# A change to a kernel

A Trainium2 kernel in raw Bass. Each change is traced through the code before it is run; then its result is given, and at the end why.

## The inputs

From the reference program:

~~~python
kernel_name = 'mk_gnn_resnorm_d4_gnn_r32_1283e8'
~~~

The reference program's inputs, by name, type and shape:

~~~text
x: float32 [50000, 128]
src: int32 [25000]
dst: int32 [25000]
edge_attr_16: float32 [25000, 16]
edge_type_8: int32 [25000]
edge_weight: float32 [25000]
edge_weight1: float32 [25000, 1]
L0_gnn_Wl0: float32 [128, 128]
L0_gnn_bl0: float32 [128]
L0_gnn_Wr0: float32 [128, 128]
L0_gnn_Wl1: float32 [128, 128]
L0_gnn_bl1: float32 [128]
L0_gnn_Wr1: float32 [128, 128]
L0_gnn_Wl2: float32 [128, 128]
L0_gnn_bl2: float32 [128]
L0_gnn_Wr2: float32 [128, 128]
L1_gnn_bond_W: float32 [16, 128]
L1_gnn_bond_b: float32 [128]
L1_gnn_eps: float32 [1]
L1_gnn_W1: float32 [128, 256]
L1_gnn_b1: float32 [256]
L1_gnn_W2: float32 [256, 128]
L1_gnn_b2: float32 [128]
L2_gnn_t: float32 [128]
L2_gnn_W1: float32 [128, 128]
L2_gnn_b1: float32 [128]
L2_gnn_g1: float32 [128]
L2_gnn_be1: float32 [128]
L2_gnn_W2: float32 [128, 128]
L2_gnn_b2: float32 [128]
L2_gnn_g2: float32 [128]
L2_gnn_be2: float32 [128]
L2_gnn_Wt: float32 [128, 128]
L2_gnn_bt: float32 [128]
L3_gnn_W1: float32 [8, 128, 128]
L3_gnn_loop_w1: float32 [128, 128]
L3_gnn_b1: float32 [128]
L3_gnn_W2: float32 [8, 128, 128]
L3_gnn_loop_w2: float32 [128, 128]
L3_gnn_b2: float32 [128]
~~~

## The kernel

This version passes the check below. Parts that the changes do not touch are left out, as marked.

~~~python
from contextlib import ExitStack
import concourse.bass as bass
from concourse import mybir
F32 = mybir.dt.float32
F16 = mybir.dt.float16
I32 = mybir.dt.int32
U16 = mybir.dt.uint16
ALU = mybir.AluOpType
ACT = mybir.ActivationFunctionType
AX = mybir.AxisListType
P = 128
N, E, D = 50000, 25000, 128
TILES = -(-E // P)
LAST = E - (TILES - 1) * P
BATCH = 7
BATCHES = TILES // BATCH
RING = 4
HALF = 512
PAIR = 2 * HALF
ROWS = HALF // P
LW = 3
NPAIR = -(-N // PAIR)
NHALF = 2 * NPAIR
BLOCKS = PAIR // P
TOP = N - PAIR
EVERY = 3
GROUP = 2
MORE = 2
REL = 8
DE = 16
HT = TILES // 2
GROUPS = -(-TILES // GROUP)
TURNS = BATCHES // RING
EPS = 1e-5
assert TILES % BATCH == 0 and BATCHES % RING == 0 and TILES % 2 == 0
SAGE, GIN, GCN, RGCN = "sage", "gin", "gcn", "rgcn"
class Round:
    def __init__(self, kind, layer, source, out, res=None, relu=False, norm=False):
        self.kind, self.layer, self.source, self.out = kind, layer, source, out
# ... lines 40 to 43 left out
class StepSemaphores:
    PAIRS = ("loaded", "put", "feature_stored", "residual", "scaled_stored", "dinv_loaded")
    NAMES = ("taken", "high", "low", "every", "out", "feature", "rows", "rows_copied", "turned", "turn_copied", "agg",
             "bn", "var", "std", "rstd", "moved", "normed", "copied", "turned_edges", "masked_done", "masked_used",
             "hidden_made", "hidden_done", "scaled", "emb_done", "emb_used", "gelu_done", "weighed_edges",
             "gain_step", "gained", "bn2", "var2", "std2", "rstd2", "moved2", "normed2", "sum_made")
    def __init__(self, shared, totals, part, rel):
# ... lines 51 to 57 left out
        self.loaded, self.stored = pair("loaded", 16 * NPAIR), pair("put", 16 * NPAIR)
        self.batch_in = one("taken", 0 if rel else BATCHES + gin)
        self.hi_done = one("high", (1 + rel) * BATCHES)
        self.lo_done = one("low", (1 + rel) * BATCHES)
        self.every_ready = one("every", NHALF)
        self.out_done = one("out", NHALF)
        self.feature_done = one("feature", NHALF)
        self.rows_done = one("rows", NHALF)
# ... lines 66 to 68 left out
        self.agg_done = one("agg", NHALF, rows and not rel)
        self.feature_stored = pair("feature_stored", 16 * NPAIR, not last)
        self.scaled_stored = pair("scaled_stored", 16 * NPAIR, gin)
        self.scaled = one("scaled", NPAIR, gin or part == 4)
        self.dinv_loaded = pair("dinv_loaded", 16 * NPAIR, gcn)
        self.gain_step, self.gained = one("gain_step", NPAIR, gcn), one("gained", NPAIR, gcn)
        self.bn2, self.var2, self.std2 = one("bn2", NPAIR, two), one("var2", NPAIR, two), one("std2", NPAIR, two)
        self.rstd2, self.moved2, self.normed2 = one("rstd2", NPAIR, two), one("moved2", NPAIR, two), one("normed2", NPAIR, two)
# ... lines 77 to 79 left out
        self.emb_done = one("emb_done", 2 * BATCHES + 2, gin)
        self.emb_used = one("emb_used", 2 * BATCHES + 4, gin)
        self.gelu_done = one("gelu_done", BATCHES + 1, gin)
        self.weighed = one("weighed_edges", BATCHES + 1, gin)
        self.res_loaded = pair("residual", 16 * NPAIR, last and part != 4)
        self.bn_done = one("bn", NHALF, last)
        self.var_done = one("var", NPAIR, last)
        self.std_done = one("std", NPAIR, last)
        self.rstd_done = one("rstd", NPAIR, last)
        self.moved = one("moved", NPAIR, last)
        self.normed = one("normed", NPAIR, last)
        self.copied = one("copied", BATCHES, rel)
        self.et_done = one("turned_edges", 2 * (BATCHES + 1), rel)
        self.masked_done = one("masked_done", 2 * REL * BATCHES, rel)
        self.masked_used = one("masked_used", REL * (2 * BATCHES + 1), rel)
class RoundSemaphores:
    def __init__(self, weights_in, weights_before, oh_ready, oh_used):
        self.weights_in, self.weights_before = weights_in, weights_before
        self.oh_ready, self.oh_used = oh_ready, oh_used
ROUNDS = [
    Round(SAGE, 0, "x", "s1", relu=True),
    Round(SAGE, 1, "s1", "s2", relu=True),
    Round(SAGE, 2, "s2", "x1", res="x", norm=True),
# ... lines 103 to 109 left out
def part_of(rd):
    return {(SAGE, 0): 0, (SAGE, 1): 1, (SAGE, 2): 2, (RGCN, 1): 0, (RGCN, 2): 2, (GIN, 0): 3, (GCN, 1): 4, (GCN, 2): 5}[rd.kind, rd.layer]
def build_gnn(nc, A, out_ap, rounds=ROUNDS):
    ctx = ExitStack()
    with ctx:
# ... lines 115 to 118 left out
        def sem(name):
            return ctx.enter_context(nc.semaphore(name))
        def flat(ap):
            return ap.rearrange("p a d -> p (a d)")
        dram = {"x": A["x"], "out": out_ap}
        feature = [nc.dram_tensor(f"feature{k}", (NHALF, P, HALF), F32, kind="Internal").ap() for k in range(2)]
        list2_dram = nc.dram_tensor("list2_scratch", (NHALF + 1, LW), U16, kind="Internal").ap()
        for name in ("s1", "s2", "x1", "x2", "x3"):
            dram[name] = nc.dram_tensor(f"node_{name}", (N, D), F32, kind="Internal").ap()
        type_dram = nc.dram_tensor("type_scratch", (BATCHES, BATCH * P), F16, kind="Internal").ap()
        dinv_dram = nc.dram_tensor("dinv_scratch", (NHALF, HALF), F32, kind="Internal").ap()
        raw = sb("raw", [P, RING * BATCH, D])
        msg = sb("msg", [P, TILES, 2 * D], F16)
        edge_v = sb("edge_v", [P, BATCH, D])
        attr_now = sb("attr_now", [P, P])
# ... lines 134 to 137 left out
        type_in = sb("type_in", [P, RING, BATCH * P], F16)
# ... lines 139 to 163 left out
        bond = sb("bond", [P, BATCH, D])
# ... lines 165 to 174 left out
        odd_i = agg_t[:, 1, 0:2 * NPAIR + 2].bitcast(I32)
# ... lines 176 to 189 left out
        before, diag = (edge_v[:, k, :] for k in range(2))
# ... lines 191 to 194 left out
        tile_no, odd_f = flat(v[:, 2:4, :])[:, 0:TILES], flat(v[:, 4:6, :])[:, 0:2 * NPAIR + 2]
# ... lines 196 to 221 left out
        QUARTERS = ((0, 4), (4, BATCH))
# ... lines 223 to 234 left out
        pads_set = sem("pads_set")
        edges_in = sem("edges_in")
        iotas = sem("iotas")
        dve_prep = sem("dve_prep")
        prep_to_pe = sem("prep_to_pe")
        pe_prep = sem("pe_prep")
        rows_ready = sem("rows_ready")
        rows_stored = sem("rows_stored")
        dinv_turned, dinv_copied, dinv_stored = sem("dinv_turned"), sem("dinv_copied"), sem("dinv_stored")
        lists_in = sem("lists_in")
        types_ready = sem("types_ready")
        types_stored = sem("types_stored")
        inv_ready = sem("inv_ready")
        passed = sem("passed")
        gathered = [sem(f"gathered{q}") for q in range(RING)]
        deg_ready, deg_root = sem("deg_ready"), sem("deg_root")
        const_pe, const_used, constants = sem("const_pe"), sem("const_used"), sem("constants")
        constants_of = {3: 1, 4: 2, 5: 3}
        per_batch = [BATCH + (rd.kind in (GIN, RGCN)) for rd in rounds]
        landed_before = [TURNS * sum(per_batch[:r]) for r in range(len(rounds))]
        def round_weights(rd):
            def rep(name):
                return A[name].partition_broadcast(P)
            if rd.kind == GIN:
                out = [(w[:, q, :], A["L1_gnn_W1"][:, q * D:(q + 1) * D]) for q in range(2)]
# ... lines 260 to 268 stand in the diff
                out = [(w[:, 0, :], A[f"L2_gnn_W{k}"]), (bias[:, :], rep(f"L2_gnn_b{k}")),
                       (gain[:, :], rep(f"L2_gnn_g{k}")), (shift[:, :], rep(f"L2_gnn_be{k}"))]
                if k == 1:
                    out += [(w[:, 1, :], A["L2_gnn_Wt"]), (t_col[:, :], A["L2_gnn_t"].rearrange("(p o) -> p o", o=1)),
                            (bt[:, :], rep("L2_gnn_bt"))]
                return out
            k = rd.layer
            return [(w[:, 0:REL, :], A[f"L3_gnn_W{k}"].rearrange("r i o -> i r o")),
                    (w[:, REL, :], A[f"L3_gnn_loop_w{k}"]), (bias[:, 0:1], A[f"L3_gnn_b{k}"].rearrange("(p o) -> p o", o=1))]
        sage_weights = [(w[:, j, :], A[f"L0_gnn_{name}"]) for j, name in enumerate(
# ... lines 279 to 284 stand in the diff
        S = [StepSemaphores(shared, totals, part_of(rd), rd.kind == RGCN) for rd in rounds]
        weights_in = sem("weights_in")
        weights_of = [16 * len(round_weights(rd)) if rd.kind != SAGE else 0 for rd in rounds]
        R = [RoundSemaphores(weights_in, sum(weights_of[:r]), sem(f"oh_ready{r}"), sem(f"oh_used{r}"))
# ... lines 289 to 294 stand in the diff
            return nc.values_load_multi_w_load_instructions(
                entries, engines=[kind], min_val=0, max_val=(1 << 16) - 1,
                skip_runtime_bounds_check_because="unsigned entries that the setup computes and clamps")[1]
        def batch_range(e0, e1):
            return e0.with_bounds(min_val=0, max_val=BATCHES), e1.with_bounds(min_val=0, max_val=BATCHES)
        def items_of(t0, i0, i1):
            return t0.with_bounds(min_val=0, max_val=TILES - EVERY), i0, i1
        def tile_of(t0, i0, i, j):
            return (t0 + (i - i0) * GROUP + (EVERY + j)).with_bounds(min_val=0, max_val=TILES - 1)
        def ring_place(i, j):
            return ((i % MORE) * GROUP + (2 * EVERY + j)).with_bounds(
                min_val=2 * EVERY, max_val=2 * EVERY + MORE * GROUP - 1)
        def each_batch(eng, e0, e1, body):
            with eng.If(e0 < e1):
                with eng.Fori(e0, e1) as e:
                    body(e.with_bounds(min_val=0, max_val=BATCHES - 1))
        def wait_apart(eng, semaphore, value):
            if isinstance(semaphore, Counted):
                semaphore, value = semaphore.semaphore, value + semaphore.base
            eng.wait_ge(semaphore, value)
            eng.sem_inc(passed, 1)
# ... lines 316 to 318 left out
        def half_of(it, a):
            return (0 if isinstance(it, int) and it == NPAIR - 1 else it * (-PAIR) + TOP) + a * HALF
# ... lines 321 to 330 left out
        def wait(eng, counted, value):
            if not isinstance(value, int) or value > 0:
                eng.wait_ge(counted.semaphore, value + counted.base)
        def run_steps(eng, step, end=NPAIR - 1, begin=2, extra=1):
            for it in range(begin):
                step(it)
            with eng.Fori(begin, end) as it:
                step(it)
            for it in range(end, NPAIR + extra):
                step(it)
        def all_stored(eng, r):
            for counted_ in S[r].stored + (S[r].scaled_stored if rounds[r].kind == GIN else []):
                wait(eng, counted_, 16 * NPAIR)
        def pair_list(eng, kind, row):
            i0, t0, e0, i1, t1, e1, i2 = unsigned(lists2[0:1, bass.ds(row * LW, 2 * LW + 1)], kind)
            return batch_range(e0, e1), (items_of(t0, i0, i1), items_of(t1, i1, i2))
        def single_list(eng, kind, row):
            i0, t0, e0, i1 = unsigned(lists2[0:1, bass.ds(row * LW, LW + 1)], kind)
            return items_of(t0, i0, i1)
        def wide_list(eng, kind, row):
            i0, t0, e0, i1, t1, same_e, i2, t2, e1 = unsigned(lists2[0:1, bass.ds(row * LW, 3 * LW)], kind)
            return batch_range(e0, e1), (items_of(t0, i0, i1), items_of(t1, i1, i2))
        def batch_list(eng, kind, it):
            e0, i0, t0, e1 = unsigned(lists2[0:1, bass.ds((it * 2 + 2) * LW + 2, LW + 1)], kind)
            return batch_range(e0, e1)
        def early_batches(eng, kind, body):
            (end,) = unsigned(lists2[0:1, LW + 2:LW + 3], kind)
            end = end.with_bounds(min_val=1, max_val=BATCHES)
            with eng.Fori(0, end) as e:
                body(e.with_bounds(min_val=0, max_val=BATCHES - 1))
            return end
        block = ctx.enter_context(nc.Block())
        @block.sync
        def _(sp):
            sp.wait_ge(pads_set, 1)
            for name, buf in edge_arrays:
                sp.dma_start(buf[:, :], A[name]).then_inc(edges_in, 16)
            flat_dst = A["dst_flat"]
            sp.dma_start(dst_rows[:, 0, :], flat_dst[0:HT * P].rearrange("(p e) -> p e", e=P)).then_inc(edges_in, 16)
# ... lines 370 to 380 left out
            def sage(r, rd, k):
                q = S[r]
                features = feature[0 if k != 2 or rd.kind == RGCN else 1]
                source_rows, res_rows = dram["x" if k in (1, 2) else rd.source], dram[rd.res or "x"]
                def load(it, a):
                    if not exists(it):
                        return
                    wait(sp, q.out_done if k else q.turned, it * 2 + (a - 1))
# ... lines 389 to 392 left out
                    if k >= 4:
                        wait(sp, q.feature_done, it * 2 + (a - 1))
                        sp.dma_start(dinv_row[:, a, :], dinv_dram[bass.ds(it * 2 + a, 1), :].partition_broadcast(P)
# ... lines 396 to 404 left out
                def store_scaled(it):
                    if not exists(it):
                        return
                    for a in range(2):
                        if isinstance(it, int) and it == NPAIR - 1:
                            wait(sp, q.scaled_stored[a], 16 * it)
                    wait(sp, q.scaled, it + 1)
                    for a in range(2):
                        sp.dma_start(half_rows(dram["s1"], it, a), half_buf(u, a)).then_inc(q.scaled_stored[a].semaphore, 16)
                def store_feature(it, a):
# ... lines 415 to 423 stand in the diff
                    wait(sp, q.rows_copied, it * 2 + (a + 1))
                    sp.dma_start(half_rows(dram[f"s{k + 1}"], it, a), half_buf(o, a)).then_inc(q.stored[a].semaphore, 16)
# ... lines 426 to 431 stand in the diff
                    wait(sp, q.scaled if k == 4 else q.normed2 if k == 5 else q.normed, it + 1)
                    for a in range(2):
                        sp.dma_start(half_rows(dram[rd.out], it, a), half_buf(o, a)).then_inc(q.stored[a].semaphore, 16)
                def step(it):
                    load(it + 1, 0)
                    if k == 3:
# ... lines 438 to 453 left out
                    elif k == 1:
# ... lines 455 to 460 left out
                    elif k == 1:
                        store_feature(it, 1)
                        store_table(it, 0)
                    else:
                        store_rows(it - 1)
                if k >= 4:
# ... lines 467 to 472 stand in the diff
                run_steps(sp, step, NPAIR - 2, begin=3 if k >= 4 else 2, extra=2 if k >= 4 else 1)
                if k == 3:
                    store_scaled(NPAIR - 1)
                if k < 2:
                    for a in range(2):
                        wait(sp, q.feature_stored[a], 16 * NPAIR)
            for dst_ap, src_ap in sage_weights:
                sp.dma_start(dst_ap, src_ap).then_inc(sage_weights_in, 16)
            for r, rd in enumerate(rounds):
                s = R[r]
                if r:
                    all_stored(sp, r - 1)
# ... lines 485 to 492 stand in the diff
        def _(pool):
            nc.gpsimd.iota(col_i[:, :], pattern=[[1, ROWS], [ROWS, P]], base=0, channel_multiplier=0).then_inc(iotas, 1)
            nc.gpsimd.iota(lane_i[:, :], pattern=[[1, 2 * P]], base=0, channel_multiplier=0).then_inc(iotas, 1)
            nc.gpsimd.iota(odd_i[:, :], pattern=[[2, NPAIR + 1], [0, 2]], base=-1, channel_multiplier=0).then_inc(iotas, 1)
            nc.gpsimd.iota(row_i[:, :], pattern=[[0, 1]], base=0, channel_multiplier=1).then_inc(iotas, 1)
            nc.gpsimd.iota(base_i[:, :], pattern=[[-PAIR, NPAIR], [HALF, 2]], base=TOP,
                           channel_multiplier=0).then_inc(iotas, 1)
            pool.wait_ge(edges_in, 16 * edge_loads)
            def gather_batch(r, src_d, e):
                for j in range(BATCH):
                    t = e * BATCH + j
                    nc.gpsimd.indirect_dma_start(
                        out=raw[:, (e % RING) * BATCH + j, :], out_offset=None, in_=src_d,
                        in_offset=bass.IndirectOffsetOnAxis(ap=src_i[:, t:t + 1], axis=0),
# ... lines 507 to 515 stand in the diff
                    if e >= RING:
                        wait(pool, q.emb_used, 2 * (e - RING + 1) + 2)
                    gather_batch(r, src_d, e)
                def hand_over(e):
                    if e < BATCHES:
                        pool.wait_ge(gathered[e % RING], 16 * (per_batch[r] * (e // RING + 1) + landed_before[r]))
                    pool.sem_inc(q.batch_in.semaphore, 1)
                def weigh(e):
                    wait(pool, q.gelu_done, e + 1)
                    at = min(e, BATCHES - 1) * BATCH
# ... lines 526 to 532 stand in the diff
                for e in range(BATCHES + 1):
                    weigh(e)
                    if e + 1 < BATCHES:
                        attributes(e + 1)
                    if e + 2 < BATCHES:
                        gather(e + 2)
                    if e < BATCHES:
                        hand_over(e + 1)
            def sage(r, src_d, rel, weight):
                q = S[r]
                if rel:
                    pool.wait_ge(types_stored, 16)
                def hand_over(e):
                    slot = e % RING
                    pool.wait_ge(gathered[slot], 16 * (per_batch[r] * (e // RING + 1) + landed_before[r]))
                    if rel:
                        wait(pool, q.et_done, 2 * e + 2)
                        nc.gpsimd.tensor_copy(edge_v[:, :, :], raw[:, slot * BATCH:(slot + 1) * BATCH, :]
                                              ).then_inc(q.copied.semaphore, 1)
                        return
                    if e == 0 and r == 0:
                        pool.wait_ge(inv_ready, 1)
                    mine = raw[:, slot * BATCH:(slot + 1) * BATCH, :]
                    share = weight[:, e * BATCH:(e + 1) * BATCH].unsqueeze(2).to_broadcast([P, BATCH, D])
                    nc.gpsimd.tensor_tensor(mine, mine, share, ALU.mult).then_inc(q.batch_in.semaphore, 1)
                for e in range(BATCHES):
                    if e >= RING:
                        wait(pool, q.copied if rel else q.lo_done, e - RING + 1)
                    gather_batch(r, src_d, e)
                    if rel:
                        if e >= RING:
# ... lines 564 to 582 stand in the diff
            PT = mybir.EngineType.Activation
            act.wait_ge(lists_in, 16)
            act.wait_ge(sage_weights_in, 16 * len(sage_weights))
            def sage(r, k, rel):
                q = S[r]
                def gelu(e):
                    wait_apart(act, q.emb_used, 2 * e + 4)
                    nc.scalar.activation(flat(edge_v[:, :, :]), flat(edge_v[:, :, :]), ACT.Gelu
                                         ).then_inc(q.gelu_done.semaphore, 1)
                def batch(e):
                    if k == 3:
                        wait_apart(act, q.weighed, e + 1)
                        nc.scalar.activation(msg[:, bass.ds(e * BATCH, BATCH), 0:D], edge_v[:, :, :], ACT.Copy
# ... lines 596 to 598 left out
                    if not rel:
                        wait_apart(act, q.batch_in, e + 1)
                    if rel:
                        for part, (j0, j1) in enumerate(QUARTERS):
                            wait_apart(act, q.masked_used, e * (2 * REL) + (REL * (part + 2)))
                            nc.scalar.activation(
                                msg[:, bass.ds(e * BATCH + j0, j1 - j0), 0:D],
# ... lines 606 to 608 left out
                    nc.scalar.activation(msg[:, bass.ds(e * BATCH, BATCH), 0:D],
                                         raw[:, bass.ds((e % RING) * BATCH, BATCH), :], ACT.Copy).then_inc(q.hi_done.semaphore, 1)
                def batches(it):
                    if exists(it + 1):
                        each_batch(act, *batch_list(act, PT, it), batch)
                def turn_copy(it, a):
# ... lines 615 to 617 left out
                    wait(act, q.out_done, it * 2 + (a - 1))
                    nc.scalar.activation(h_t[:, a, :], p_tr[:, :], ACT.Copy).then_inc(q.turn_copied.semaphore, 1)
                def sums_out(it, a):
                    if not exists(it):
                        return
                    wait(act, q.out_done, it * 2 + (a + 1))
                    wait(act, q.hidden_made, it * 4 + (2 * a - 2))
                    nc.scalar.activation(agg_t[:, a, :], p_agg[:, a, :], ACT.Copy).then_inc(q.feature_done.semaphore, 1)
                def hidden(it, a):
                    if not exists(it):
                        return
                    wait(act, q.rows_done, it * 2 + (a - 1))
# ... lines 630 to 633 left out
                def feature_out(it, a):
                    if not exists(it):
                        return
                    wait(act, q.out_done, it * 2 + (a + 1))
                    wait(act, q.rows_done, it * 2 + (a - 1))
                    if k < 2:
                        wait(act, q.feature_stored[a], it * 16)
                    nc.scalar.activation(half_buf(u, a), (p_agg if k or rel else p_dense)[:, a, :],
                                         ACT.Relu if k < 2 else ACT.Identity,
                                         bias=bias[:, 0:1] if rel else sage_bias[:, k:k + 1]
                                         ).then_inc(q.feature_done.semaphore, 1)
                def table_out(it, a):
                    if not exists(it):
                        return
                    wait(act, q.rows_done, it * 2 + (a + 1))
                    wait(act, q.stored[a], it * 16)
                    nc.scalar.activation(half_buf(o, a), (p_dense if rel else p_wide)[:, a, :], ACT.Copy).then_inc(q.rows_copied.semaphore, 1)
# ... lines 651 to 670 left out
                def relu_out(it, a):
                    if exists(it):
                        wait_apart(act, q.rows_done, it * 2 + (a + 1))
                        nc.scalar.activation(flat(v_ring[:, bass.ds((it % 2) * BLOCKS + 4 * a, 4), :]), p_dense[:, a, :], ACT.Relu
                                             ).then_inc(q.rows_copied.semaphore, 1)
                def normalise_rows(it):
# ... lines 677 to 679 left out
                    wait(act, q.scaled if k == 4 else q.gained, it)
# ... lines 681 to 685 left out
                def scale_rows(it):
                    if not exists(it):
                        return
                    wait(act, q.gained, it + 1)
# ... lines 690 to 705 left out
                    for a in range(2):
                        wait(act, q.stored[a], it * 16)
                    for b in range(BLOCKS):
                        last = nc.scalar.activation(o[:, b, :], total[:, b, :], ACT.Identity,
                                                    bias=nmr[1][:, b:b + 1], scale=rstd[1][:, b:b + 1])
                    last.then_inc(q.normed2.semaphore, 1)
# ... lines 712 to 724 stand in the diff
                        return
                    if k == 0:
                        turn_copy(it, 1)
                        feature_out(it, 0)
                        table_out(it - 1, 1)
                        turn_copy(it + 1, 0)
                        feature_out(it, 1)
                        table_out(it, 0)
                    elif k == 1:
# ... lines 734 to 737 left out
                    elif k == 3:
# ... lines 739 to 752 left out
                early_batches(act, PT, batch)
                if k == 0:
                    turn_copy(0, 0)
                elif k == 3:
                    sums_out(0, 0)
                elif k < 3:
                    feature_out(0, 0)
                run_steps(act, step, begin=3 if k >= 4 else 2, extra=2 if k >= 4 else 1)
            for r, rd in enumerate(rounds):
                s = R[r]
                if rd.kind == SAGE:
                    sage(r, rd.layer, False)
                    if rd.layer == 2:
# ... lines 766 to 768 left out
                act.wait_ge(s.weights_in, weights_of[r] + s.weights_before)
                sage(r, part_of(rd), rd.kind == RGCN)
        @block.tensor
        def _(pe):
            PT = mybir.EngineType.PE
# ... lines 774 to 808 left out
            def sage(r, k, rel):
                q, rounds_s = S[r], R[r]
# ... lines 811 to 820 left out
                if rel:
                    pe.sem_inc(q.et_done.semaphore, 2)
                    pe.sem_inc(q.masked_used.semaphore, REL)
                into = p_dense if rel else p_wide
                def embed(e):
                    wait_apart(pe, q.batch_in, e + 1)
                    for part, (j0, j1) in enumerate(QUARTERS):
                        wait_apart(pe, q.emb_used, 2 * e + (part + 1))
                        nc.tensor.matmul(embedded[part][:, 0:(j1 - j0) * D], attr_now[0:BATCH * DE + 1, :],
                                         flat(bond[0:BATCH * DE + 1, j0:j1, :]), start=True, stop=True
                                         ).then_inc(q.emb_done.semaphore, 1)
                def batch(e):
# ... lines 833 to 836 left out
                    if not is_zero(e):
                        wait_apart(pe, q.lo_done, e * 2)
# ... lines 839 to 851 left out
                def item(a, t, slot, first):
                    oh = tile_ap(onehot, slot)
                    if k == 2 and not rel:
# ... lines 855 to 862 left out
                def items(it, a, these):
                    t0, i0, i1 = these
                    wait(pe, q.feature_done if k or rel else q.agg_done, it * 2 + (a - 1))
                    wait_apart(pe, q.every_ready, it * 2 + (a + 1))
                    for j in range(EVERY):
                        item(a, (t0 + j).with_bounds(min_val=0, max_val=TILES - 1), EVERY * a + j, j == 0)
                    with pe.If(i0 < i1):
                        with pe.Fori(i0, i1) as i:
# ... lines 871 to 874 left out
                def first_half(it, a, these):
                    items(it, a, these)
                    if k >= 3:
# ... lines 878 to 882 left out
                        last.then_inc(q.out_done.semaphore, 1)
                        return
                    if k:
                        wait(pe, q.loaded[a], it * 16 + 16)
                        nc.tensor.matmul(p_agg[:, a, :], w[:, REL if rel else 3 if k == 1 else 5, :], half_buf(h_in, a), start=False,
                                         stop=True, skip_group_check=True).then_inc(q.out_done.semaphore, 1)
# ... lines 889 to 894 left out
                def second_half(it, a):
# ... lines 896 to 898 left out
                    if rel:
                        nc.tensor.matmul(p_agg[:, a, :], w[:, REL, :], h_t[:, a, :], start=False, stop=True,
                                         skip_group_check=True).then_inc(q.out_done.semaphore, 1)
# ... lines 902 to 905 left out
                    nc.tensor.matmul(p_dense[:, a, :], w[:, 0, :], agg_t[:, a, :], start=False, stop=True
                                     ).then_inc(q.out_done.semaphore, 1)
# ... lines 908 to 915 left out
                def biased_rows(it, a):
# ... lines 917 to 925 left out
                    last.then_inc(q.rows_done.semaphore, 1)
                def layer_rows(it, a):
# ... lines 928 to 935 left out
                    last.then_inc(q.rows_done.semaphore, 1)
                def residual_sum(it, a):
                    if not exists(it):
                        return
                    wait(pe, q.gained, it)
# ... lines 941 to 944 left out
                def rows(it, a):
# ... lines 946 to 949 left out
                    for b in range(4):
                        if k < 2 and not rel:
# ... lines 952 to 955 left out
                    last.then_inc(q.rows_done.semaphore, 1)
                def step(it):
                    if exists(it + 1):
                        these, (now, after) = (wide_list if rel or k == 3 else pair_list)(pe, PT, it * 2 + 1)
                    elif exists(it):
                        now = single_list(pe, PT, it * 2 + 1)
                    if k == 3:
                        if exists(it + 1):
                            each_batch(pe, *these, batch)
                        if exists(it):
                            first_half(it, 1, now)
                        hidden(it, 0)
                        biased_rows(it - 1, 1)
                        if exists(it + 1):
                            wait_apart(pe, q.lo_done, these[1])
                            first_half(it + 1, 0, after)
# ... lines 972 to 974 left out
                    if k >= 4:
                        if exists(it):
                            first_half(it, 1, now)
# ... lines 978 to 981 left out
                        if exists(it + 1):
                            first_half(it + 1, 0, after)
                        layer_rows(it, 1)
                        return
                    if rel and exists(it + 1):
                        each_batch(pe, *these, batch)
                    if exists(it):
                        first_half(it, 1, now)
# ... lines 990 to 994 left out
                    if exists(it + 1):
                        if rel:
                            wait_apart(pe, q.lo_done, these[1] * 2)
                        first_half(it + 1, 0, after)
                    if k == 0:
                        second_half(it, 1)
                        rows(it, 0)
# ... lines 1002 to 1007 stand in the diff
                    wait_apart(pe, q.lo_done, end * (1 + rel))
                first_half(0, 0, single_list(pe, PT, 0))
                run_steps(pe, step, begin=3 if k >= 4 else 2, extra=2 if k >= 4 else 1)
            for r, rd in enumerate(rounds):
                s = R[r]
                if rd.kind == SAGE:
                    sage(r, rd.layer, False)
                    continue
                pe.wait_ge(s.weights_in, weights_of[r] + s.weights_before)
                if rd.kind == GCN and rd.layer == 1:
# ... lines 1018 to 1020 left out
                sage(r, part_of(rd), rd.kind == RGCN)
        @block.vector
        def _(dve):
            PT = mybir.EngineType.DVE
# ... lines 1025 to 1031 left out
            V.memset(bond[:, :, :], 0.0)
            V.memset(attr_now[:, :], 1.0).then_inc(pads_set, 1)
# ... lines 1034 to 1110 left out
            link(V.tensor_scalar(o[g, 1, 0:BATCHES], colf[g, 0:BATCHES], float(BATCH), needed, ALU.mult, ALU.is_lt))
            link(V.tensor_reduce(n_batches[g, :], o[g, 1, 0:BATCHES], AX.X, ALU.add))
            link(V.tensor_scalar(some, rowf[g, :], 1.0 / 3.0, 0.5, ALU.mult, ALU.add))
            link(V.tensor_scalar(some, some, float(BATCHES), None, ALU.min))
            link(V.tensor_tensor(n_batches[g, :], n_batches[g, :], some, ALU.max))
            link(V.tensor_scalar(far, rowf[g, :], float(NHALF - 1), float(BATCHES), ALU.is_equal, ALU.mult))
# ... lines 1117 to 1170 left out
            def sage_round(r, k, rel):
                q, rounds_s = S[r], R[r]
                def embedded_sum(e):
                    wait_apart(dve, q.batch_in, e + 1)
                    for part, (j0, j1) in enumerate(QUARTERS):
                        wait_apart(dve, q.emb_done, 2 * e + (part + 1))
                        V.tensor_tensor(
                            edge_v[:, j0:j1, :], raw[:, bass.ds((e % RING) * BATCH + j0, j1 - j0), :],
                            embedded[part][:, 0:(j1 - j0) * D].rearrange("p (j d) -> p j d", d=D), ALU.add
                            ).then_inc(q.emb_used.semaphore, 1)
                def batch(e):
                    if k == 3:
                        wait_apart(dve, q.hi_done, e + 1)
                        V.tensor_tensor(msg[:, bass.ds(e * BATCH, BATCH), D:2 * D], edge_v[:, :, :],
                                        msg[:, bass.ds(e * BATCH, BATCH), 0:D], ALU.subtract
                                        ).then_inc(q.lo_done.semaphore, 1)
                        wait_apart(dve, q.lo_done, e + 1)
                        embedded_sum(e + 1)
                        return
                    if rel:
# ... lines 1191 to 1200 left out
                        for part, (j0, j1) in enumerate(QUARTERS):
                            wait(dve, q.hi_done, e * 2 + (part + 1))
                            V.tensor_tensor(msg[:, bass.ds(e * BATCH + j0, j1 - j0), D:2 * D],
                                            related[part][:, 0:(j1 - j0) * D].rearrange("p (j d) -> p j d", d=D),
                                            msg[:, bass.ds(e * BATCH + j0, j1 - j0), 0:D], ALU.subtract
                                            ).then_inc(q.lo_done.semaphore, 1)
                        return
                    wait(dve, q.hi_done, e + 1)
                    V.tensor_tensor(msg[:, bass.ds(e * BATCH, BATCH), D:2 * D],
                                    raw[:, bass.ds((e % RING) * BATCH, BATCH), :],
                                    msg[:, bass.ds(e * BATCH, BATCH), 0:D], ALU.subtract).then_inc(q.lo_done.semaphore, 1)
                def onehots(it, a, these):
                    t0, i0, i1 = these
                    def compare(slot, t):
                        return V.tensor_scalar(tile_ap(onehot, slot), iota[:, :], dst_f[:, bass.ds(t, 1)],
                                               negbase[:, bass.ds(it * 2 + a, 1)], ALU.subtract, ALU.is_equal)
                    if k:
                        wait(dve, q.out_done, it * 2 + (a - 1))
                    elif rel:
                        wait(dve, q.turned, it * 2 + (a - 1))
                    for j in range(EVERY):
                        last = compare(EVERY * a + j, (t0 + j).with_bounds(min_val=0, max_val=TILES - 1))
                    last.then_inc(q.every_ready.semaphore, 1)
                    with dve.If(i0 < i1):
                        with dve.Fori(i0, i1) as i:
                            dve.wait_ge(rounds_s.oh_used, i + 1)
                            for j in range(GROUP):
                                last = compare(ring_place(i, j), tile_of(t0, i0, i, j))
                            last.then_inc(rounds_s.oh_ready, 1)
                def sums(it, a):
                    if k or rel or not exists(it):
                        return
                    wait(dve, q.turned, it * 2 + (a + 1))
                    wait(dve, q.out_done, it * 2 + (a - 1))
                    V.tensor_copy(agg_t[:, a, :], p_agg[:, a, :]).then_inc(q.agg_done.semaphore, 1)
                def degrees(it, a):
                    if k != 2 or rel or not exists(it):
                        return
                    wait_apart(dve, q.out_done, it * 2 + (a + 1))
                    V.tensor_reduce(deg[:, bass.ds(it * BLOCKS + 4 * a, 4)],
                                    p_dense[:, a, 0:16].rearrange("p (b c) -> p b c", c=4)[:, :, 0:3], AX.X, ALU.add)
                def add(it, a):
                    if k < 2 or not exists(it):
                        return
                    wait(dve, q.rows_done, it * 2 + (a + 1))
# ... lines 1246 to 1248 left out
                    V.tensor_tensor(v_ring[:, bass.ds((it % 2) * BLOCKS + 4 * a, 4), :],
                                    (p_dense if rel or k == 3 else p_wide)[:, a, :].rearrange("p (b d) -> p b d", d=D),
# ... lines 1251 to 1273 left out
                def scaled_sums(it, a):
                    if not exists(it):
                        return
                    wait(dve, q.out_done, it * 2 + (a + 1))
                    wait(dve, q.dinv_loaded[a], it * 16 + 16)
                    wait(dve, q.rows_done, it * 2 + (a - 1))
# ... lines 1280 to 1283 left out
                def gain_and_shift(it):
# ... lines 1285 to 1289 left out
                    if k == 4:
                        V.tensor_tensor(u[:, :, :], u[:, :, :], wide(bt), ALU.add).then_inc(q.gained.semaphore, 1)
# ... lines 1292 to 1294 left out
                    V.tensor_tensor(total[:, :, :], u[:, :, :], p_wide[:, :, :].rearrange("p a (b d) -> p (a b) d", d=D),
                                    ALU.add).then_inc(q.gained.semaphore, 1)
                    wait_apart(dve, q.gained, it + 1)
# ... lines 1298 to 1314 left out
                def gcn_step(it):
                    if exists(it + 1):
                        these, (now, after) = pair_list(dve, PT, it * 2 + 2)
                        each_batch(dve, *these, batch)
                        onehots(it + 1, 0, now)
# ... lines 1320 to 1322 left out
                    if exists(it + 1):
                        onehots(it + 1, 1, after)
# ... lines 1325 to 1338 left out
                def gin_step(it):
                    if exists(it + 1):
                        these, (now, after) = pair_list(dve, PT, it * 2 + 2)
                        each_batch(dve, *these, batch)
                        onehots(it + 1, 0, now)
# ... lines 1344 to 1346 left out
                    if exists(it + 1):
                        onehots(it + 1, 1, after)
# ... lines 1349 to 1351 left out
                def step(it):
# ... lines 1353 to 1359 left out
                    if exists(it + 1):
                        these, (now, after) = pair_list(dve, PT, it * 2 + 2)
                        each_batch(dve, *these, batch)
                    degrees(it, 0)
                    if exists(it + 1):
                        onehots(it + 1, 0, now)
                    scale_and_move(it - 1)
                    add(it, 0)
                    statistics(it, 0)
                    sums(it, 1)
                    degrees(it, 1)
                    if exists(it + 1):
# ... lines 1372 to 1383 stand in the diff
                if k == 3:
                    scale_rows(NPAIR - 1)
            def exact_parts(row, parts):
                link(V.tensor_copy(part_half[0], row[0:3, :]))
                link(V.tensor_tensor(part_rest, row[0:3, :], part_half[0], ALU.subtract))
                link(V.tensor_copy(part_half[1], part_rest))
# ... lines 1390 to 1417 left out
            for r, rd in enumerate(rounds):
                s = R[r]
                if rd.kind == SAGE:
                    sage_round(r, rd.layer, False)
                    if rd.layer < 2:
# ... lines 1423 to 1432 left out
                dve.wait_ge(s.weights_in, weights_of[r] + s.weights_before)
                if rd.kind != RGCN:
                    round_constants(part_of(rd))
                sage_round(r, part_of(rd), rd.kind == RGCN)
def kernel(**inputs):
# ... lines 1438 to 1446 left out
    def by_batch(a):
        full = _np.zeros((TILES * P, DE), a.dtype)
        full[:E] = a[::-1]
        return _np.ascontiguousarray(full.reshape(BATCHES, BATCH, P, DE).transpose(0, 1, 3, 2)).reshape(
            BATCHES, BATCH * DE, P)
    nc = _bacc.Bacc("TRN2", target_bir_lowering=False, num_devices=1)
    laid = {"dst_flat": _np.ascontiguousarray(_np.asarray(inputs["dst"])[::-1])}
    for name, a in inputs.items():
# ... lines 1455 to 1457 left out
        elif name == "edge_attr_16":
            a = by_batch(a)
        elif name == "L1_gnn_b1":
# ... lines 1461 to 1463 left out
    for name, a in laid.items():
        arrays[f"in_{name}"] = a
        aps[name] = nc.dram_tensor(f"in_{name}", a.shape, _mybir.dt.from_np(a.dtype), kind="ExternalInput").ap()
    out = nc.dram_tensor("out", (N, D), F32, kind="ExternalOutput").ap()
    build_gnn(nc, aps, out)
    return _run(nc, [arrays], core_ids=[0]).results[0]["out"]
~~~

## The check

Each version is built for the chip and then run in the instruction-level simulator with its race detector on. The run must end, and the outputs must be finite and agree with the reference within bounds. A version can fail by a data race, a semaphore race, a deadlock, NaN or inf, wrong values, a read of memory that it has not written, or a refusal by the build. The simulator fills memory that was never written with NaN and refuses most reads of bytes that still belong to an earlier tile. The race detector takes semaphore waits and drains, with what follows from them, as order. Queue order serves between TensorE's matmuls and transposes, except in the row-tile case below; on another engine it does not order a compute instruction's write after an earlier compute instruction's read, whatever the distance. It also counts as data races, when nothing orders them, two engines on one PSUM bank and 32-partition quadrant, reads included; two matmuls from different row tiles of one tiling mode into one bank and quadrant; and two Pool instructions in which different Q7 cores both read or both write the same 16 partitions, the cores being counted from each operand's start partition. A wait on an engine's compute instruction covers its earlier compute instructions. Most reads of SBUF or PSUM bytes last written under another tensor's name are refused, padding included.

## Change 1, to the kernel above

~~~diff
--- before.py
+++ after.py
@@ -260,9 +260,6 @@
                 out += [(w[:, 2 + q, :], A["L1_gnn_W2"][q * P:(q + 1) * P, :]) for q in range(2)]
                 out += [(bias[:, :], rep("L1_gnn_b2")), (b1_col[:, :], A["L1_gnn_b1"]),
                         (one_eps[:, :], rep("L1_gnn_eps"))]
-                for j in range(BATCH):
-                    out.append((bond[j * DE:(j + 1) * DE, j, :], A["L1_gnn_bond_W"]))
-                    out.append((bond[BATCH * DE:BATCH * DE + 1, j, :], A["L1_gnn_bond_b"].partition_broadcast(1)))
                 return out
             if rd.kind == GCN:
                 k = rd.layer
@@ -279,6 +276,10 @@
             ("Wl0", "Wr0", "Wl1", "Wr1", "Wl2", "Wr2"))]
         sage_weights += [(sage_bias[:, k:k + 1], A[f"L0_gnn_bl{k}"].rearrange("(p o) -> p o", o=1)) for k in range(3)]
         sage_weights_in = sem("sage_weights_in")
+        bond_weights = [(bond[j * DE:(j + 1) * DE, j, :], A["L1_gnn_bond_W"]) for j in range(BATCH)]
+        bond_weights += [(bond[BATCH * DE:BATCH * DE + 1, j, :], A["L1_gnn_bond_b"].partition_broadcast(1))
+                         for j in range(BATCH)]
+        bond_in = sem("bond_in")
         shared = {name: sem(name) for name in StepSemaphores.NAMES}
         shared.update({f"{name}{a}": sem(f"{name}{a}") for name in StepSemaphores.PAIRS for a in range(2)})
         totals = dict.fromkeys(shared, 0)
@@ -289,6 +290,8 @@
              for r in range(len(rounds))]
         def is_zero(it):
             return isinstance(it, int) and it == 0
+        def is_last(it):
+            return isinstance(it, int) and it == NPAIR - 1
         def exists(it):
             return not isinstance(it, int) or 0 <= it < NPAIR
         def unsigned(entries, kind):
@@ -415,9 +418,19 @@
                     if exists(it):
                         wait(sp, q.feature_done, it * 2 + (a + 1))
                         sp.dma_start(half_block(feature[k], it, a), half_buf(u, a)).then_inc(q.feature_stored[a].semaphore, 16)
+                def next_weights():
+                    if r + 1 == len(rounds) or rounds[r + 1].kind == SAGE:
+                        return
+                    wait(sp, q.rows_done, NHALF)
+                    if k == 4:
+                        wait(sp, q.gained, NPAIR)
+                    for dst_ap, src_ap in round_weights(rounds[r + 1]):
+                        sp.dma_start(dst_ap, src_ap).then_inc(R[r + 1].weights_in, 16)
                 def store_table(it, a):
                     if not exists(it):
                         return
+                    if isinstance(it, int) and it == NPAIR - 1 and a == 0:
+                        next_weights()
                     if isinstance(it, int) and it == NPAIR - 1:
                         for a_ in range(2):
                             wait(sp, q.stored[a_], 16 * it)
@@ -426,6 +439,8 @@
                 def store_rows(it):
                     if not exists(it):
                         return
+                    if isinstance(it, int) and it == NPAIR - 1:
+                        next_weights()
                     for a in range(2):
                         if isinstance(it, int) and it == NPAIR - 1:
                             wait(sp, q.stored[a], 16 * it)
@@ -467,6 +482,9 @@
                     sp.wait_ge(dinv_stored, 16)
                 load(0, 0)
                 load(0, 1)
+                if r == 1:
+                    for dst_ap, src_ap in bond_weights:
+                        sp.dma_start(dst_ap, src_ap).then_inc(bond_in, 16)
                 if k == 3:
                     sp.wait_ge(dinv_copied, 1)
                     sp.dma_start(dinv_dram, h_t[0:NHALF, 0, :]).then_inc(dinv_stored, 16)
@@ -485,8 +503,6 @@
                 if rd.kind == SAGE:
                     sage(r, rd, rd.layer)
                     continue
-                for dst_ap, src_ap in round_weights(rd):
-                    sp.dma_start(dst_ap, src_ap).then_inc(s.weights_in, 16)
                 sage(r, rd, part_of(rd))
             all_stored(sp, len(rounds) - 1)
         @block.gpsimd
@@ -507,9 +523,11 @@
                     ).then_inc(gathered[e % RING], 16)
             def gin_edges(r, src_d):
                 q = S[r]
+                pool.dma_start(attr_now[0:BATCH * DE, :], A["edge_attr_16"][0:1, :, :].rearrange("o f e -> f (o e)")
+                               ).then_inc(gathered[0], 16)
+                all_stored(pool, r - 1)
                 def attributes(e):
-                    if e:
-                        wait(pool, q.emb_done, 2 * e)
+                    wait(pool, q.emb_done, 2 * e)
                     pool.dma_start(attr_now[0:BATCH * DE, :], A["edge_attr_16"][e:e + 1, :, :].rearrange("o f e -> f (o e)")
                                    ).then_inc(gathered[e % RING], 16)
                 def gather(e):
@@ -526,7 +544,6 @@
                     share = ew1[:, at:at + BATCH].unsqueeze(2).to_broadcast([P, BATCH, D])
                     nc.gpsimd.tensor_tensor(edge_v[:, :, :], edge_v[:, :, :], share, ALU.mult
                                             ).then_inc(q.weighed.semaphore, 1)
-                attributes(0)
                 gather(0)
                 hand_over(0)
                 gather(1)
@@ -564,19 +581,19 @@
                             wait(pool, q.lo_done, 2 * (e - RING + 1))
                         pool.dma_start(type_in[:, e % RING, :], type_dram[e:e + 1, :].partition_broadcast(P)
                                        ).then_inc(gathered[e % RING], 16)
-                    if e > 1:
+                    if e > 2:
                         hand_over(e - 1)
-                    elif e == 0:
-                        hand_over(0)
+                    elif e < 2:
+                        hand_over(e)
                 hand_over(BATCHES - 1)
             for r, rd in enumerate(rounds):
                 s = R[r]
-                if r:
-                    all_stored(pool, r - 1)
                 src_d = dram[rd.source]
                 if rd.kind == GIN:
                     gin_edges(r, src_d)
                     continue
+                if r:
+                    all_stored(pool, r - 1)
                 sage(r, src_d, int(rd.kind == RGCN), ew if rd.kind == GCN else inv_e)
         @block.scalar
         def _(act):
@@ -712,13 +729,18 @@
                 def step(it):
                     batches(it)
                     if k >= 4:
-                        relu_out(it - 1, 1)
+                        if not is_last(it - 1):
+                            relu_out(it - 1, 1)
                         deviation(it - 1)
+                        if is_last(it):
+                            relu_out(it, 0)
+                            relu_out(it, 1)
                         if k == 4:
                             scale_rows(it - 2)
                         else:
                             second_deviation(it - 2)
-                        relu_out(it, 0)
+                        if not is_last(it):
+                            relu_out(it, 0)
                         normalise_rows(it - 1)
                         if k == 5:
                             second_normalise(it - 2)
@@ -1002,6 +1024,7 @@
                     else:
                         rows(it, 1)
                 if k == 3:
+                    pe.wait_ge(bond_in, 16 * len(bond_weights))
                     embed(0)
                 if rel or k == 3:
                     end = early_batches(pe, PT, batch)
@@ -1372,12 +1395,14 @@
                         onehots(it + 1, 1, after)
                     add(it, 1)
                     statistics(it, 1)
+                if r:
+                    wait(dve, S[r - 1].out_done, NHALF)
+                now, after = pair_list(dve, PT, 0)[1]
+                onehots(0, 0, now)
+                onehots(0, 1, after)
                 if k == 3:
                     embedded_sum(0)
                 early_batches(dve, PT, batch)
-                now, after = pair_list(dve, PT, 0)[1]
-                onehots(0, 0, now)
-                onehots(0, 1, after)
                 if k >= 4:
                     scaled_sums(0, 0)
                 run_steps(dve, step, begin=3 if k >= 3 else 2, extra=2 if k >= 4 else 1)
~~~

### Trace

1. Hunks in order.
 - `round_weights` for GIN loses 14 `bond` loads. They return as `bond_weights` on a new semaphore `bond_in`, issued by SP at `r == 1`.
 - `is_last` is added.
 - `next_weights` is added. SP loads the weights of round r+1 inside `store_table`/`store_rows` at the last pair, and the load at the round's start goes.
 - Pool: the first `attr_now` load moves ahead of `all_stored(pool, r - 1)`, `attributes(0)` goes, and `hand_over(1)` comes one trip earlier.
 - ACT: for `k >= 4` both `relu_out` calls of the last pair come before `scale_rows`/`second_deviation`.
 - PE: waits on `bond_in` before `embed(0)`.
 - DVE: waits on `S[r - 1].out_done`, and the first two `onehots` come before `embedded_sum(0)` and `early_batches`.

2. `bond`. Its writer is `V.memset(bond…)`, followed by `V.memset(attr_now…).then_inc(pads_set, 1)`, which covers it. SP waits on `pads_set` at its start, so the 14 DMAs land after the memset. There are 7 + 7 entries, and PE waits for 16*14 = 224, the exact full count. The only printed reader is `embed`. The bias row is partition 112, and the tile pieces are 16j to 16j+16, so they are disjoint. Any alias of `bond` would be in lines left out. `weights_of` is computed from `round_weights`, so its GIN total shrinks with the list.

3. `weights_in` is one semaphore over all rounds. Can increments of r+1 meet a wait of round r? They are issued after `rows_done` reaches NHALF in round r. PE produces that only after its own weight wait and after consuming ACT and DVE products of that round, which follow theirs. Round r's loads had fully landed by then. Counts of r+1 cannot stand in for those of r.

4. Does `next_weights` overwrite weights still in use?
 - SAGE 2 to GIN: `w[:, 0..3]` are replaced. PE reads of `w` precede the last `rows_done`, and a wait covers earlier PE instructions.
 - GIN to GCN 1: `b1_col` is used in ACT's hidden stage, ahead of the rows. `gain`, `shift` and `bt` have no printed reader in part 3.
 - GCN 1 to GCN 2: DVE reads `gain` and `bt` in `gain_and_shift`, later than the rows. `if k == 4: wait(sp, q.gained, NPAIR)` closes this.
 - GCN 2 to RGCN: `gained` is not awaited, but RGCN loads only `w` and `bias[:, 0:1]`, not `gain` or `shift`.
 - RGCN 1 to RGCN 2: `bias` is read by ACT's `feature_out`, whose `feature_done` the rows consume.

5. Can SP block for ever in `next_weights`? In `store_rows` the following waits (`normed`, `scaled`, `normed2` at NPAIR) already imply all rows. In `store_table(NPAIR-1, 0)` the wait rises from copies through 2*NPAIR-1 to `rows_done` 2*NPAIR. The last rows need ACT's `feature_out(NPAIR-1, 1)`, which wants `feature_stored[1]` at 16*(NPAIR-1), from the pair before. `table_out(NPAIR-1, 0)` wants `stored[0]` at 16*(NPAIR-1), also earlier. Nothing needs a later SP DMA.

6. The early weights remove an implicit `all_stored` ahead of PE. Could PE write PSUM that DVE still reads from the last round? In GIN, `embed(0)` waits on `batch_in`, and Pool increments that only after `all_stored(pool, r - 1)` inside `gin_edges`. In RGCN, PE's batches hang on `copied`, again after Pool's `all_stored`. In GCN, the first items need `msg`, made from gathers behind the same line. The small GCN 1 product at lines 1018-1020 and the scratch of `exact_parts` are left out, so their bank and bytes cannot be judged.

7. Pool in GIN. `attr_now` was preset to 1.0 before `pads_set`; Pool waited for `edges_in`, which comes from SP after `pads_set`. The early load adds 16 to `gathered[0]` after all earlier hand-overs, and `hand_over(0)` still waits for 16*(8 + landed). In the loop `attributes(1)` waits for `emb_done` 2, and the last is `attributes(27)` with 54. Index 0 is loaded once.

8. Pool in `sage`, by trip: e=0 hands over 0, e=1 hands over 1, e=2 none, e=3 hands over 2, and e=27 hands over 26. Then the final call hands over 27. Each occurs once. For RGCN, `hand_over(1)` waits for `et_done` 4: 2 pre-counted and 2 from batch 0, which needs only batch 0's data. No cycle arises.

9. DVE's early one-hots. `onehots(0, …)` has no positive `out_done` wait of its own, so the slots could still be read by PE from the previous round. `wait(dve, S[r - 1].out_done, NHALF)` closes slots 0..5 and the ring places. PE's matmuls complete in order by the Trainium skill's TensorE page, so the last `out_done` covers every item.

10. Can the early one-hots deadlock? Each ring group waits for `oh_used` i+1, while PE reaches `first_half(0, 0)` only after its early batches, which need DVE's `lo_done`. So the groups of the first pair must fit the ring's credit, MORE = 2 if the left-out lines grant that. With 25000 sorted edges over 50000 nodes, a half of 512 nodes has about 256 edges. The half beginning at edge 0 spans at most three tiles, all fixed EVERY slots. The other, starting near 256, spans three or four tiles, so at most one group. The wait is met without PE for such a distribution.

11. ACT's tail for `k >= 4`, step NPAIR-1: `relu_out(N-2, 1)`, `deviation(N-2)`, `relu_out(N-1, 0)`, `relu_out(N-1, 1)`, then the stages of N-3. Step N skips the pair already done. Each half is done once. `rows_done` 2*NPAIR comes from PE's `layer_rows(it, 1)` at the end of step N-1. Its printed needs are `first_half` and DVE's `scaled_sums(N-1, 1)`. A cycle would require DVE to wait for `normed` of N-2 or `std2` of N-3 before that sum; lines 1320-1322 and 1325-1338 are left out.

12. `relu_out(N-1, ·)` writes `v_ring` slot (N-1)%2, which ACT's `normalise_rows(N-3)` presumably read. ACT queue order does not order a write after a read. Formerly `scale_rows(N-3)`, waiting for `gained` N-2, stood before the write. What remains is `deviation(N-2)` and `rows_done`, both behind DVE work that may follow its wait for `normed` of N-3. Whether it does depends on the left-out DVE order. The suspicion stays open, without a printed failure.

13. Weighing: no printed line gives a certain fault. The open places are the `v_ring` order and the hidden DVE order, then aliases behind the early weights. The riskiest new access, early one-hots over slots PE was reading, is closed by the `out_done` wait. The forecast is a pass, with a data race as the chief alternative.

Verdict before the run: it passes the check (chance of passing: 64 in 100).

### Result

The version read memory that it had not written, or went out of bounds.

~~~text
RuntimeError: Attempt to read data for sbuf tensor msg (id: 7) accessed memory that's partially uninitialized
~~~

## Trying a fix

The message names `msg` (id 7) as partly unwritten; its reader is not named. `ACT` and `DVE` fill `msg` batch by batch, and `items` on PE reads it, likely in `item`. For plain SAGE and GCN, PE skips `early_batches` and its `lo_done` wait: in `first_half(0, 0)`, `items` waits only for `every_ready` before its first `item`. Formerly `onehots(0, 0, now)` stood behind `early_batches` on DVE, so its increment proved those batches finished. The change put it in front. In round 0, `first_half(0, 0)` can now run before batch 0 exists. PE must wait for the early `lo_done` count, read from `lists2[0:1, LW + 2:LW + 3]`. That count covers both halves of pair 0; later `onehots` still follow `each_batch`. GIN and RGCN already wait. Waiting on PE keeps the early one-hots.

~~~diff
--- before.py
+++ after.py
@@ -1030,4 +1030,7 @@
                     end = early_batches(pe, PT, batch)
                     wait_apart(pe, q.lo_done, end * (1 + rel))
+                else:
+                    (end,) = unsigned(lists2[0:1, LW + 2:LW + 3], PT)
+                    wait_apart(pe, q.lo_done, end.with_bounds(min_val=1, max_val=BATCHES))
                 first_half(0, 0, single_list(pe, PT, 0))
                 run_steps(pe, step, begin=3 if k >= 4 else 2, extra=2 if k >= 4 else 1)
~~~

The new wait puts both written halves of every early batch before PE's first item, and restores the order behind ACT that `every_ready` used to carry. Its later increments follow the counted ones on DVE. The risk is a deadlock if the first pair needs more ring groups than the credit, since PE now waits for batches behind the one-hots. The hidden `v_ring` order and early weights may still hold a second fault; a pass is more likely. Chance of passing: 73 in 100.

The patched version passed the check.

The run confirms that PE's wait on `lo_done` is enough for the check; the patched version was not run on a chip. The patch cures the fault and keeps the early one-hots. It gives up no overlap that the kernel had before the change, since PE then also stood behind all early batches. The ring credit rests on left-out lines, and the early weights were not tested alone. No other printed place needs this wait.

## Why change 1 failed

A semaphore increment on a compute instruction vouches for the instruction that carries it and for the earlier compute instructions of its engine, not for later ones; the check's text says that a wait on a compute instruction covers the earlier ones. Before the change that rule protected `msg`: `every_ready` came after DVE's early writes, and those had waited for ACT's half through `wait(dve, q.hi_done, e + 1)`. That round 0 is the one that failed is likely.

A chip could be harmed too, since the Trainium skill's architecture overview says engines meet only through semaphores: garbage in round 0, the previous round's messages later (not run).

The trace in hindsight. Step 9 examined the moved `onehots` only for overwriting slots that PE still reads. It never asked what PE had learned from `every_ready` besides the one-hots.

Step 10 is false where it says PE reaches `first_half(0, 0)` "only after its early batches, which need DVE's `lo_done`". The printed guard `if rel or k == 3:` limits that to RGCN and GIN. Step 6 has the same error for GCN: "the first items need `msg`" is a data need, not a wait, so that reason for safe PSUM reuse fell as well, although `every_ready` still followed all of DVE's instructions of the round before. The patched version supplies the wait that both steps assumed. Step 13's "no printed line gives a certain fault" falls with them: the guard and the moved `onehots` calls are both printed.

Step 10's "sorted edges" and about 256 edges per half were also assumed, not derived from printed lines. The `v_ring` order left open in step 12 is unchanged in the patched version, which met no race there in the simulator.

To carry over. When a producer's increment is moved ahead of other work on its engine, list everything that its waiters drew from the old position, and check each round kind for a wait that still covers those writes.
